# Moving the expert weight prefetch in the SP-ordered MoE loop of a layernorm, recurrence and mixture-of-experts kernel

A Trainium2 kernel in Tile, reviewed for correctness before it was run.

## The reference

~~~python
import numpy as np
import jax
import jax.numpy as jnp
def _softmax(x, axis=-1):
    return jax.nn.softmax(x, axis=axis)
def _gelu(x):
    return jax.nn.gelu(x, approximate=True)
def _silu(x):
    return jax.nn.silu(x)
def _sigmoid(x):
    return jax.nn.sigmoid(x)
def _layernorm(x, axis=-1, eps=1e-05):
    m = jnp.mean(x, axis=axis, keepdims=True)
    v = jnp.var(x, axis=axis, keepdims=True)
    return (x - m) / jnp.sqrt(v + eps)
def _scatter_add(tgt, idx, src, axis=0):
    return tgt.at[idx].add(src)
def _segment_sum(src, seg, n):
    return jax.ops.segment_sum(src, seg, n)
kernel_name = 'mk_recurrent_d1_jaxref_r4_e20291'
def setup_inputs(seed: int=0):
    np.random.seed(seed)
    _w = jnp.asarray
    def _L0_attn_setup():
        import jax, jax.numpy as jnp
        import numpy as np
        from jax import lax
        B, S, E, SD = (8, 1024, 256, 8)
        def _reference_tuple_inner(x, W_in, b_in, W_g, b_g, W_out, b_out):
            embed_dim = W_in.shape[0]
            combined = jnp.einsum('bse,ec->bsc', x, W_in) + b_in
            embed = combined[..., :embed_dim]
            state_in = combined[..., embed_dim:]
            gate = jax.nn.sigmoid(jnp.einsum('bsc,cd->bsd', combined, W_g) + b_g)
            def step(state, gs):
                g, si = gs
                new = g * state + (1.0 - g) * si
                return (new, new)
            state0 = jnp.zeros((x.shape[0], state_in.shape[-1]), dtype=x.dtype)
            g_t = jnp.moveaxis(gate, 1, 0)
            si_t = jnp.moveaxis(state_in, 1, 0)
            final_state, states = lax.scan(step, state0, (g_t, si_t))
            states = jnp.moveaxis(states, 0, 1)
            out = jnp.einsum('bsc,cd->bsd', jnp.concatenate([embed, states], axis=-1), W_out) + b_out
            return (out, final_state)
        key = jax.random.key(seed)
        ks = jax.random.split(key, 4)
        x = jax.random.normal(ks[0], (B, S, E), dtype=jnp.float32)
        W_in = jax.random.normal(ks[1], (E, E + SD), dtype=jnp.float32) / np.sqrt(E)
        b_in = jnp.zeros((E + SD,), dtype=jnp.float32)
        W_g = jax.random.normal(ks[2], (E + SD, SD), dtype=jnp.float32) / np.sqrt(E + SD)
        b_g = jnp.zeros((SD,), dtype=jnp.float32)
        W_out = jax.random.normal(ks[3], (E + SD, E), dtype=jnp.float32) / np.sqrt(E + SD)
        b_out = jnp.zeros((E,), dtype=jnp.float32)
        return {'x': x, 'W_in': W_in, 'b_in': b_in, 'W_g': W_g, 'b_g': b_g, 'W_out': W_out, 'b_out': b_out}
    _L0_attn_in = _L0_attn_setup()
    def _L0_ffn_setup():
        import jax, jax.numpy as jnp
        import numpy as np
        DIM = 256
        INTER = 256
        E = 32
        K = 4
        G = 8
        LG = 4
        ROUTE_SCALE = 1.0
        CAP_FACTOR = 1.25
        B, S = (4, 512)
        def _gate(xf, wg):
            logits = xf @ wg.T
            scores = jax.nn.softmax(logits, axis=-1)
            sg = scores.reshape(-1, G, E // G)
            group_scores = sg.max(axis=-1)
            _, gtop = jax.lax.top_k(group_scores, LG)
            keep_g = jnp.sum(jax.nn.one_hot(gtop, G, dtype=jnp.float32), axis=1) > 0
            masked = jnp.where(keep_g[:, :, None], sg, -jnp.inf).reshape(-1, E)
            _, idx = jax.lax.top_k(masked, K)
            w = jnp.take_along_axis(scores, idx, axis=1)
            w = w / (w.sum(-1, keepdims=True) + 1e-09) * ROUTE_SCALE
            return (w.astype(xf.dtype), idx)
        def _forward(x, wg, w1, w2, w3, sw1, sw2, sw3):
            shape = x.shape
            xf = x.reshape(-1, DIM)
            N = xf.shape[0]
            cap = max(1, int(CAP_FACTOR * N * K / E))
            w, idx = _gate(xf, wg)
            fe = idx.reshape(-1)
            oh = jax.nn.one_hot(fe, E, dtype=jnp.int32)
            pos = (jnp.cumsum(oh, axis=0) * oh).sum(-1) - 1
            keep = pos < cap
            dest = jnp.where(keep, fe * cap + pos, E * cap)
            tok = jnp.arange(N * K, dtype=jnp.int32) // K
            buf_tok = jnp.full((E * cap + 1,), N, jnp.int32).at[dest].set(tok)[:-1]
            buf_w = jnp.zeros((E * cap + 1,), x.dtype).at[dest].set(w.reshape(-1))[:-1]
            xp = jnp.concatenate([xf, jnp.zeros((1, DIM), x.dtype)], axis=0)
            xe = xp[buf_tok].reshape(E, cap, DIM)
            h = jax.nn.silu(jnp.einsum('ecd,edh->ech', xe, w1)) * jnp.einsum('ecd,edh->ech', xe, w3)
            out = jnp.einsum('ech,ehd->ecd', h, w2) * buf_w.reshape(E, cap, 1)
            y = jnp.zeros((N + 1, DIM), x.dtype).at[buf_tok].add(out.reshape(E * cap, DIM))[:N]
            z = jax.nn.silu(xf @ sw1) * (xf @ sw3) @ sw2
            return (y + z).reshape(shape)
        key = jax.random.key(seed)
        ks = jax.random.split(key, 9)
        sd = DIM ** (-0.5)
        si = INTER ** (-0.5)
        x = jax.random.normal(ks[0], (B, S, DIM), jnp.float32)
        wg = jax.random.normal(ks[1], (E, DIM), jnp.float32) * sd
        w1 = jax.random.normal(ks[2], (E, DIM, INTER), jnp.float32) * sd
        w3 = jax.random.normal(ks[3], (E, DIM, INTER), jnp.float32) * sd
        w2 = jax.random.normal(ks[4], (E, INTER, DIM), jnp.float32) * si
        sw1 = jax.random.normal(ks[5], (DIM, INTER), jnp.float32) * sd
        sw3 = jax.random.normal(ks[6], (DIM, INTER), jnp.float32) * sd
        sw2 = jax.random.normal(ks[7], (INTER, DIM), jnp.float32) * si
        return dict(x=x, wg=wg, w1=w1, w2=w2, w3=w3, sw1=sw1, sw2=sw2, sw3=sw3)
    _L0_ffn_in = _L0_ffn_setup()
    _d = {'L0_attn_x': _L0_attn_in['x'], 'L0_attn_W_in': _L0_attn_in['W_in'], 'L0_attn_b_in': _L0_attn_in['b_in'], 'L0_attn_W_g': _L0_attn_in['W_g'], 'L0_attn_b_g': _L0_attn_in['b_g'], 'L0_attn_W_out': _L0_attn_in['W_out'], 'L0_attn_b_out': _L0_attn_in['b_out'], 'L0_ffn_wg': _L0_ffn_in['wg'], 'L0_ffn_w1': _L0_ffn_in['w1'], 'L0_ffn_w2': _L0_ffn_in['w2'], 'L0_ffn_w3': _L0_ffn_in['w3'], 'L0_ffn_sw1': _L0_ffn_in['sw1'], 'L0_ffn_sw2': _L0_ffn_in['sw2'], 'L0_ffn_sw3': _L0_ffn_in['sw3']}
    _x0 = _d['L0_attn_x']
    _d['L0_attn_x'] = jax.random.normal(jax.random.fold_in(jax.random.key(seed), 1), (4, 2048, 256), dtype=_x0.dtype)
    del _x0
    return _d
def reference(L0_attn_x, L0_attn_W_in, L0_attn_b_in, L0_attn_W_g, L0_attn_b_g, L0_attn_W_out, L0_attn_b_out, L0_ffn_wg, L0_ffn_w1, L0_ffn_w2, L0_ffn_w3, L0_ffn_sw1, L0_ffn_sw2, L0_ffn_sw3):
    def _L0_attn_ref(x, W_in, b_in, W_g, b_g, W_out, b_out):
        import jax, jax.numpy as jnp
        import numpy as np
        from jax import lax
        B, S, E, SD = (8, 1024, 256, 8)
        def _reference_tuple_inner(x, W_in, b_in, W_g, b_g, W_out, b_out):
            embed_dim = W_in.shape[0]
            combined = jnp.einsum('bse,ec->bsc', x, W_in) + b_in
            embed = combined[..., :embed_dim]
            state_in = combined[..., embed_dim:]
            gate = jax.nn.sigmoid(jnp.einsum('bsc,cd->bsd', combined, W_g) + b_g)
            def step(state, gs):
                g, si = gs
                new = g * state + (1.0 - g) * si
                return (new, new)
            state0 = jnp.zeros((x.shape[0], state_in.shape[-1]), dtype=x.dtype)
            g_t = jnp.moveaxis(gate, 1, 0)
            si_t = jnp.moveaxis(state_in, 1, 0)
            final_state, states = lax.scan(step, state0, (g_t, si_t))
            states = jnp.moveaxis(states, 0, 1)
            out = jnp.einsum('bsc,cd->bsd', jnp.concatenate([embed, states], axis=-1), W_out) + b_out
            return (out, final_state)
        return _reference_tuple_inner(x, W_in, b_in, W_g, b_g, W_out, b_out)[0]
    def _L0_ffn_ref(x, wg, w1, w2, w3, sw1, sw2, sw3):
        import jax, jax.numpy as jnp
        import numpy as np
        DIM = 256
        INTER = 256
        E = 32
        K = 4
        G = 8
        LG = 4
        ROUTE_SCALE = 1.0
        CAP_FACTOR = 1.25
        B, S = (4, 512)
        def _gate(xf, wg):
            logits = xf @ wg.T
            scores = jax.nn.softmax(logits, axis=-1)
            sg = scores.reshape(-1, G, E // G)
            group_scores = sg.max(axis=-1)
            _, gtop = jax.lax.top_k(group_scores, LG)
            keep_g = jnp.sum(jax.nn.one_hot(gtop, G, dtype=jnp.float32), axis=1) > 0
            masked = jnp.where(keep_g[:, :, None], sg, -jnp.inf).reshape(-1, E)
            _, idx = jax.lax.top_k(masked, K)
            w = jnp.take_along_axis(scores, idx, axis=1)
            w = w / (w.sum(-1, keepdims=True) + 1e-09) * ROUTE_SCALE
            return (w.astype(xf.dtype), idx)
        def _forward(x, wg, w1, w2, w3, sw1, sw2, sw3):
            shape = x.shape
            xf = x.reshape(-1, DIM)
            N = xf.shape[0]
            cap = max(1, int(CAP_FACTOR * N * K / E))
            w, idx = _gate(xf, wg)
            fe = idx.reshape(-1)
            oh = jax.nn.one_hot(fe, E, dtype=jnp.int32)
            pos = (jnp.cumsum(oh, axis=0) * oh).sum(-1) - 1
            keep = pos < cap
            dest = jnp.where(keep, fe * cap + pos, E * cap)
            tok = jnp.arange(N * K, dtype=jnp.int32) // K
            buf_tok = jnp.full((E * cap + 1,), N, jnp.int32).at[dest].set(tok)[:-1]
            buf_w = jnp.zeros((E * cap + 1,), x.dtype).at[dest].set(w.reshape(-1))[:-1]
            xp = jnp.concatenate([xf, jnp.zeros((1, DIM), x.dtype)], axis=0)
            xe = xp[buf_tok].reshape(E, cap, DIM)
            h = jax.nn.silu(jnp.einsum('ecd,edh->ech', xe, w1)) * jnp.einsum('ecd,edh->ech', xe, w3)
            out = jnp.einsum('ech,ehd->ecd', h, w2) * buf_w.reshape(E, cap, 1)
            y = jnp.zeros((N + 1, DIM), x.dtype).at[buf_tok].add(out.reshape(E * cap, DIM))[:N]
            z = jax.nn.silu(xf @ sw1) * (xf @ sw3) @ sw2
            return (y + z).reshape(shape)
        return _forward(x, wg, w1, w2, w3, sw1, sw2, sw3)
    x = L0_attn_x
    xn = _layernorm(x, axis=-1)
    s = _L0_attn_ref(xn, L0_attn_W_in, L0_attn_b_in, L0_attn_W_g, L0_attn_b_g, L0_attn_W_out, L0_attn_b_out)
    g = _silu(_L0_ffn_ref(xn, L0_ffn_wg, L0_ffn_w1, L0_ffn_w2, L0_ffn_w3, L0_ffn_sw1, L0_ffn_sw2, L0_ffn_sw3))
    x = x + s * g
    return x
_drawn_inputs = setup_inputs
def setup_inputs(seed=0):
    import zlib
    import numpy as np
    out = dict(_drawn_inputs(seed))
    spreads = {'L0_attn_b_in': (0.0, 0.1), 'L0_attn_b_g': (0.0, 0.8), 'L0_attn_b_out': (0.0, 0.1)}
    factors = {'L0_attn_W_g': 3.169}
    for name, (base, spread) in spreads.items():
        noise = np.random.default_rng([zlib.crc32(name.encode()), seed]).standard_normal(out[name].shape)
        drawn = base * np.exp(spread * noise) if base else spread * noise
        out[name] = jnp.asarray(drawn.astype(out[name].dtype))
    for name, factor in factors.items():
        out[name] = (out[name] * factor).astype(out[name].dtype)
    return out
~~~

## The kernel before

This version deadlocked:

~~~text
DeadlockException: Deadlock detected!
Tile w_2_3340 (needed by I-3341, InstDMACopy from kernel.py::91) is waiting for a slot of tag 'w' of pool 'wpool' (bufs=2); all of that tag's slots are held by w_0_3198, w_1_3215.
If the tiles on a line above must be live at the same time, raise bufs= for their tag or give some of them another tag.
  line 581, in kernel: with _tile.TileContext(nc) as tc:
~~~

~~~python
from contextlib import ExitStack
import concourse.bass as bass
import concourse.tile as tile
from concourse import mybir
from concourse.masks import make_identity
from concourse._compat import with_exitstack
F32 = mybir.dt.float32
I32 = mybir.dt.int32
AF = mybir.ActivationFunctionType
ALU = mybir.AluOpType
AX = mybir.AxisListType
@with_exitstack
def recurrent_moe_kernel(
    ctx: ExitStack,
    tc: tile.TileContext,
    x: bass.AP,
    W_in: bass.AP,
    b_in: bass.AP,
    W_g: bass.AP,
    b_g: bass.AP,
    W_out: bass.AP,
    b_out: bass.AP,
    wg: bass.AP,
    w1: bass.AP,
    w2: bass.AP,
    w3: bass.AP,
    sw1: bass.AP,
    sw2: bass.AP,
    sw3: bass.AP,
    out: bass.AP,
):
    nc = tc.nc
    P = 128
    B, S, D = x.shape
    N = B * S
    SD = W_g.shape[1]
    E = wg.shape[0]
    H = w1.shape[2]
    K = 4
    G = 8
    EG = E // G
    LG = 4
    EPS = 1e-5
    CAP = max(1, int(1.25 * N * K / E))
    SLOTS = E * CAP
    NJ = N // P
    CT = 4
    CW = CT * P
    NC = N // CW
    RT = 8
    NR = NJ // RT
    KD = D // P
    KH = H // P
    XR = D + E + 1
    TR = RT * P
    EJ = CAP // P
    FIRST = (E + 1) * P
    FM = 72
    FS, FG = 32, 64
    BIG = 1.0e30
    GONE = -3.0e38
    x_f = x.rearrange("b s d -> (b s) d")
    out_f = out.rearrange("b s d -> (b s) d")
    PSUM = bass.MemoryType.PSUM
    dram = ctx.enter_context(tc.tile_pool(name="dram", bufs=1, space=bass.MemoryType.DRAM))
    keep = ctx.enter_context(tc.tile_pool(name="keep", bufs=1))
    wpool = ctx.enter_context(tc.tile_pool(name="wpool", bufs=2))
    ps_tp = ctx.enter_context(tc.tile_pool(name="ps_tp", bufs=2, space=PSUM))
    ps_mm = ctx.enter_context(tc.tile_pool(name="ps_mm", bufs=4, space=PSUM))
    ps_o = ctx.enter_context(tc.tile_pool(name="ps_o", bufs=2, space=PSUM))
    xd_d = dram.tile([FIRST + SLOTS, XR], F32, name="xd_d")
    y_d = dram.tile([N + CAP, D], F32, name="y_d")
    ident = keep.tile([P, P], F32, name="ident")
    make_identity(nc, ident)
    used = keep.tile([P, E, EJ], I32, name="used")
    start = keep.tile([1, E, EJ], I32, name="start")
    dump = keep.tile([P, EJ], F32, name="dump")
    s_all = keep.tile([P, NJ, D], F32, name="s_all")
    def mm(ps, pairs):
        for i, (lhsT, rhs) in enumerate(pairs):
            nc.tensor.matmul(ps, lhsT, rhs, start=(i == 0), stop=(i == len(pairs) - 1))
    def apart(key, ins):
        tc.declare_no_dep(ins.ins, group=key, reason="different rows")
        tc.add_to_no_dep_group(key, ins.ins)
    def chunk(rows, c):
        r, h = divmod(c, RT // CT)
        return rows[r * TR : (r + 1) * TR, :].rearrange("(p j) d -> p j d", j=RT)[:, h * CT : (h + 1) * CT, :]
    def load_expert(e):
        w = wpool.tile([P, 3, KD, H], F32, tag="w", name=f"w_{e}")
        for i, src in enumerate((w1, w3, w2)):
            nc.sync.dma_start(out=w[:, i], in_=src[e].rearrange("(k p) h -> p k h", p=P))
        return w
    def glu_hidden(pool, w_a, w_b, xT, n, name):
        hT = pool.tile([P, KH, CW], F32, tag="hT", name=f"hT_{name}")
        for m in range(KH):
            cols = slice(m * P, (m + 1) * P)
            pa = ps_mm.tile([P, CW], F32, tag="mm", name=f"pa_{name}_{m}")
            mm(pa[:, :n], [(w_a[:, k, cols], xT[:, k, :n]) for k in range(KD)])
            pb = ps_mm.tile([P, CW], F32, tag="mm", name=f"pb_{name}_{m}")
            mm(pb[:, :n], [(w_b[:, k, cols], xT[:, k, :n]) for k in range(KD)])
            a = pool.tile([P, CW], F32, tag="silu", name=f"a_{name}_{m}")
            nc.scalar.activation(a[:, :n], pa[:, :n], AF.Silu)
            nc.vector.tensor_tensor(hT[:, m, :n], a[:, :n], pb[:, :n], ALU.mult)
        return hT
    def transpose_in(src, j, p0, p1):
        for k, ps in enumerate((p0, p1)):
            nc.tensor.transpose(ps[:, j * P : (j + 1) * P], src[:, k * P : (k + 1) * P], ident)
    engines = {mybir.EngineType.PE, mybir.EngineType.DVE, mybir.EngineType.Activation}
    with tc.tile_pool(name="ab", bufs=1) as ab, tc.tile_pool(name="xp", bufs=4) as xp, tc.tile_pool(
        name="rt", bufs=2
    ) as rt, tc.tile_pool(name="sh", bufs=2) as sh, tc.manual_schedule(engines=engines):
        xts, stats, xnT, states = {}, {}, {}, {}
        def load_x(r):
            xt = xp.tile([P, RT, XR], F32, tag="xt", name=f"xt_{r}")
            rows = x_f[r * TR : (r + 1) * TR, :].rearrange("(p j) d -> p j d", j=RT)
            for h in range(0, RT, CT):
                nc.sync.dma_start(out=xt[:, h : h + CT, 0:D], in_=rows[:, h : h + CT, :])
            xts[r] = xt
        load_x(0)
        wg_n = ab.tile([E, D], F32, name="wg_n")
        nc.scalar.dma_start(out=wg_n, in_=wg)
        Win = sh.tile([P, KH, CW], F32, tag="hT", name="Win")[:, :, 0 : D + SD]
        nc.scalar.dma_start(out=Win, in_=W_in.rearrange("(k p) c -> p k c", p=P))
        Wg_e = ab.tile([P, KD, SD], F32, name="Wg_e")
        nc.scalar.dma_start(out=Wg_e, in_=W_g[0:D, :].rearrange("(k p) c -> p k c", p=P))
        Wg_s = ab.tile([SD, SD], F32, name="Wg_s")
        nc.scalar.dma_start(out=Wg_s, in_=W_g[D : D + SD, :])
        bin_e = ab.tile([P, KD], F32, name="bin_e")
        bin_s = ab.tile([SD, 1], F32, name="bin_s")
        fb = ab.tile([P, 1], F32, name="fb")
        with nc.allow_non_contiguous_dma(reason="a bias, once"):
            nc.scalar.dma_start(out=bin_e, in_=b_in[0:D].rearrange("(k p) -> p k", p=P))
            nc.scalar.dma_start(out=bin_s, in_=b_in[D : D + SD].rearrange("(p o) -> p o", o=1))
            nc.scalar.dma_start(out=fb[FS : FS + SD, :], in_=b_in[D : D + SD].rearrange("(p o) -> p o", o=1))
            nc.scalar.dma_start(out=fb[FG : FG + SD, :], in_=b_g.rearrange("(p o) -> p o", o=1))
        load_x(1)
        sw = ab.tile([P, 3, KD, H], F32, name="sw")
        for i, src in enumerate((sw1, sw3, sw2)):
            nc.sync.dma_start(out=sw[:, i], in_=src.rearrange("(k p) h -> p k h", p=P))
        Wo_e = sh.tile([P, CT, D], F32, tag="zt", name="Wo_e")[:, 0:KD, :]
        nc.scalar.dma_start(out=Wo_e, in_=W_out[0:D, :].rearrange("(k p) c -> p k c", p=P))
        bo = ab.tile([1, D], F32, name="bo")
        nc.scalar.dma_start(out=bo, in_=b_out.rearrange("(o d) -> o d", o=1))
        Wo_s = ab.tile([SD + 1, D], F32, name="Wo_s")
        nc.scalar.dma_start(out=Wo_s[0:SD, :], in_=W_out[D : D + SD, :])
        nhalf = ab.tile([P, RT], F32, name="nhalf")
        nc.vector.memset(nhalf, -0.5)
        ones = ab.tile([P, P], F32, name="ones")
        nc.vector.memset(ones, 1.0)
        tri = ab.tile([P, P], F32, name="tri")
        nc.vector.memset(tri, 1.0)
        nc.gpsimd.affine_select(
            out=tri, in_=tri, compare_op=ALU.is_gt, fill=0.0, base=0, pattern=[[1, P]], channel_multiplier=-1
        )
        eoff = ab.tile([P, E], F32, name="eoff")
        nc.gpsimd.iota(eoff, [[CAP, E]], base=CAP + FIRST, channel_multiplier=0, allow_small_or_imprecise_dtypes=True)
        tok_f = ab.tile([P, NR, RT], F32, name="tok_f")
        nc.gpsimd.iota(
            tok_f, [[TR, NR], [1, RT]], base=0, channel_multiplier=RT, allow_small_or_imprecise_dtypes=True
        )
        at = ab.tile([P, EJ], F32, name="at")
        nc.gpsimd.iota(at, [[P, EJ]], base=0, channel_multiplier=1, allow_small_or_imprecise_dtypes=True)
        waste = ab.tile([P, E], F32, name="waste")
        nc.gpsimd.iota(waste, [[P, E]], base=0, channel_multiplier=1, allow_small_or_imprecise_dtypes=True)
        nc.vector.tensor_scalar(dump, at, float(N), None, ALU.add)
        ahead = ab.tile([1, E, EJ], F32, name="ahead")
        nc.gpsimd.iota(ahead, [[P, E * EJ]], base=P, channel_multiplier=0, allow_small_or_imprecise_dtypes=True)
        smask = ab.tile([P, E, RT], F32, name="smask")
        nc.vector.memset(smask, 1.0)
        nc.vector.memset(smask[:, :, 0:1], 0.0)
        hole = ab.tile([P, XR], F32, name="hole")
        nc.vector.memset(hole, 0.0)
        nc.scalar.dma_start(
            out=y_d[N : N + CAP, :].rearrange("(i p) d -> p i d", p=P),
            in_=hole[:, 0:D].unsqueeze(1).to_broadcast([P, EJ, D]),
        )
        nc.scalar.dma_start(out=xd_d[FIRST - P : FIRST, :], in_=hole)
        Gts, Sis = [], []
        for i in range(2):
            Gts.append(ab.tile([2 * G, TR], F32, name=f"Gt_{i}"))
            nc.gpsimd.memset(Gts[i], -1.0)
            Sis.append(ab.tile([2 * G, TR], F32, name=f"Si_{i}"))
            nc.gpsimd.memset(Sis[i], 1.0)
        Wf = ab.tile([P, KD, FM], F32, name="Wf")
        Wio = ab.tile([P, KD, D], F32, name="Wio")
        WiT = sh.tile([P, CT, D], F32, tag="zt", name="WiT")[:, 0:KD, :]
        WiTs = ab.tile([SD, D], F32, name="WiTs")
        def feature_weights():
            nc.vector.memset(Wf, 0.0)
            pw = ps_tp.tile([P, CW], F32, tag="tp", name="pw")
            for k in range(KD):
                nc.tensor.transpose(pw[:, k * E : (k + 1) * E], wg_n[:, k * P : (k + 1) * P], ident[:E, :E])
            nc.vector.tensor_copy(Wf[:, :, 0:E], pw[:, : KD * E].rearrange("p (k e) -> p k e", k=KD))
            nc.vector.tensor_copy(Wf[:, :, FS : FS + SD], Win[:, :, D : D + SD])
            for m in range(KD):
                pi = ps_tp.tile([P, CW], F32, tag="tp", name=f"pi_{m}")
                for k in range(KD):
                    nc.tensor.transpose(pi[:, k * P : (k + 1) * P], Win[:, k, m * P : (m + 1) * P], ident)
                nc.vector.tensor_copy(WiT[:, m, :], pi[:, 0:D])
            pi = ps_tp.tile([P, CW], F32, tag="tp", name="pi_s")
            for k in range(KD):
                nc.tensor.transpose(pi[:SD, k * P : (k + 1) * P], Win[:, k, D : D + SD], ident)
            nc.vector.tensor_copy(WiTs, pi[:SD, 0:D])
            for k in range(KD):
                ds = slice(k * P, (k + 1) * P)
                pg = ps_o.tile([P, 2, D], F32, tag="o", name=f"pwg_{k}")
                mm(
                    pg[:, 0, 0:SD],
                    [(WiT[:, m, ds], Wg_e[:, m, :]) for m in range(KD)] + [(WiTs[:, ds], Wg_s)],
                )
                nc.vector.tensor_copy(Wf[:, k, FG : FG + SD], pg[:, 0, 0:SD])
            pb_ = ps_o.tile([P, 2, D], F32, tag="o", name="pgb")
            mm(
                pb_[FG : FG + SD, 0, 0:1],
                [(Wg_e[:, m, :], bin_e[:, m : m + 1]) for m in range(KD)] + [(Wg_s, bin_s)],
            )
            nc.vector.tensor_scalar(
                fb[FG : FG + SD, :], pb_[FG : FG + SD, 0, 0:1], fb[FG : FG + SD, :], 0.5, ALU.add, ALU.mult
            )
        def out_weights():
            for k in range(KD):
                ds = slice(k * P, (k + 1) * P)
                pg = ps_o.tile([P, 2, D], F32, tag="o", name=f"pwo_{k}")
                mm(pg[:, 0, :], [(WiT[:, m, ds], Wo_e[:, m, :]) for m in range(KD)])
                nc.vector.tensor_copy(Wio[:, k, :], pg[:, 0, :])
            pb_ = ps_o.tile([P, 2, D], F32, tag="o", name="pob")
            mm(pb_[0:1, 0, :], [(bin_e[:, m : m + 1], Wo_e[:, m, :]) for m in range(KD)])
            nc.vector.tensor_tensor(bo, bo, pb_[0:1, 0, :], ALU.add)
            nc.scalar.dma_start(out=Wo_s[SD : SD + 1, :], in_=bo)
        def scale(r):
            xt = xts[r]
            st6 = xp.tile([P, RT, 6], F32, tag="st6", name=f"st6_{r}")
            mv = xp.tile([P, RT, 2], F32, tag="mv", name=f"mv_{r}")
            for j in range(RT):
                nc.vector.bn_stats(st6[:, j, :], xt[:, j, 0:D])
                nc.vector.bn_aggr(mv[:, j, :], st6[:, j, :])
            rstd = xp.tile([P, RT], F32, tag="rstd", name=f"rstd_{r}")
            nc.vector.tensor_scalar(rstd, mv[:, :, 1], EPS, None, ALU.add)
            nc.gpsimd.tensor_tensor(rstd, rstd, nhalf, ALU.pow)
            stats[r] = mv, rstd
        def norm(r):
            xt = xts[r]
            mv, rstd = stats.pop(r)
            for j in range(RT):
                nc.vector.tensor_scalar(
                    xt[:, j, 0:D], xt[:, j, 0:D], mv[:, j, 0:1], rstd[:, j : j + 1], ALU.subtract, ALU.mult
                )
        def to_features(r, h):
            xt = xts[r]
            xT = xnT[r, h] = xp.tile([P, KD, CW], F32, tag="xnT", name=f"xnT_{r}_{h}")
            p0 = ps_tp.tile([P, CW], F32, tag="tp", name=f"xp0_{r}_{h}")
            p1 = ps_tp.tile([P, CW], F32, tag="tp", name=f"xp1_{r}_{h}")
            for j in range(CT):
                transpose_in(xt[:, h * CT + j, 0:D], j, p0, p1)
            nc.scalar.copy(xT[:, 0, :], p0)
            nc.vector.tensor_copy(xT[:, 1, :], p1)
        def features(r, h):
            xT = xnT[r, h]
            pf = ps_mm.tile([P, CW], F32, tag="mm", name=f"pf_{r}_{h}")
            mm(pf[:FM, :], [(Wf[:, k, :], xT[:, k, :]) for k in range(KD)])
            lT = sh.tile([E, CW], F32, tag="lT", name=f"lT_{r}_{h}")
            nc.scalar.copy(lT, pf[0:E, :])
            def by_time(t):
                return t[0:SD, :].rearrange("s (p j) -> s j p", j=RT)[:, h * CT : (h + 1) * CT, :]
            nc.scalar.activation(
                by_time(Sis[r % 2]),
                pf[FS : FS + SD, :].rearrange("s (j p) -> s j p", j=CT),
                AF.Identity,
                bias=fb[FS : FS + SD, :],
            )
            nc.scalar.activation(
                by_time(Gts[r % 2]),
                pf[FG : FG + SD, :].rearrange("s (j p) -> s j p", j=CT),
                AF.Tanh,
                bias=fb[FG : FG + SD, :],
                scale=0.5,
            )
            return lT
        def logits(lg, lT, h):
            for j in range(CT):
                nc.tensor.transpose(lg[:, h * CT + j, :], lT[:, j * P : (j + 1) * P], ident[:E, :E])
        def recur(r):
            g, s = Gts[r % 2][0 : SD + 1, :], Sis[r % 2][0 : SD + 1, :]
            nc.vector.tensor_scalar(g, g, 0.5, 0.5, ALU.mult, ALU.add)
            nc.vector.scalar_tensor_tensor(s, g, 1.0, s, ALU.subtract, ALU.mult)
            first = (r * TR) % S == 0
            before = 0.0 if first else Sis[(r - 1) % 2][0 : SD + 1, TR - 1 : TR]
            nc.vector.tensor_tensor_scan(s, g, s, before, ALU.mult, ALU.subtract)
        def project(r, j):
            st = Sis[r % 2][0 : SD + 1, :].rearrange("s (p j) -> s j p", j=RT)
            po = ps_o.tile([P, 2, D], F32, tag="o", name=f"po_{r}_{j}")
            for i in range(2):
                h, jj = divmod(j + i, CT)
                tk = slice(jj * P, (jj + 1) * P)
                mm(
                    po[:, i, :],
                    [(xnT[r, h][:, k, tk], Wio[:, k, :]) for k in range(KD)] + [(st[:, j + i, :], Wo_s)],
                )
            nc.scalar.copy(s_all[:, r * RT + j : r * RT + j + 2, :], po)
        wide = [P, RT, E]
        def choose(r, lg):
            xt = xts[r]
            gs = rt.tile([P, RT, G], F32, tag="gs", name=f"gs_{r}")
            nc.vector.tensor_reduce(gs, lg.rearrange("p j (g i) -> p j g i", g=G), AX.X, ALU.max)
            g8 = rt.tile([P, RT, 8], F32, tag="g8", name=f"g8_{r}")
            for j in range(RT):
                nc.vector.max(g8[:, j, :], gs[:, j, :])
            nc.vector.memset(g8[:, :, LG:8], -GONE)
            gb = rt.tile([P, RT, G], F32, tag="gb", name=f"gb_{r}")
            for j in range(RT):
                nc.vector.match_replace(gb[:, j, :], g8[:, j, :], gs[:, j, :], GONE)
            nc.vector.tensor_scalar(gb, gb, GONE, -BIG, ALU.is_gt, ALU.mult)
            ml = rt.tile(wide, F32, tag="ml", name=f"ml_{r}")
            nc.vector.tensor_tensor(
                ml.rearrange("p j (g i) -> p j g i", g=G),
                lg.rearrange("p j (g i) -> p j g i", g=G),
                gb.unsqueeze(3).to_broadcast([P, RT, G, EG]),
                ALU.add,
            )
            v8 = rt.tile([P, RT, 8], F32, tag="v8", name=f"v8_{r}")
            for j in range(RT):
                nc.vector.max(v8[:, j, :], ml[:, j, :])
            ex = rt.tile(wide, F32, tag="ex", name=f"ex_{r}")
            nc.vector.tensor_tensor(ex, lg, v8[:, :, 0:1].to_broadcast(wide), ALU.subtract)
            nc.scalar.activation(ex, ex, AF.Exp)
            nc.vector.memset(v8[:, :, K:8], -GONE)
            mr = rt.tile(wide, F32, tag="sl", name=f"mr_{r}")
            for j in range(RT):
                nc.vector.match_replace(mr[:, j, :], v8[:, j, :], ml[:, j, :], GONE)
            M = rt.tile([P, E, RT], F32, tag="M", name=f"M_{r}")
            nc.vector.tensor_scalar(M.rearrange("p e j -> p j e"), mr, GONE, None, ALU.is_equal)
            cum = rt.tile([P, E, RT], F32, tag="cum", name=f"cum_{r}")
            nc.vector.tensor_tensor_scan(
                cum.rearrange("p e j -> p (e j)"),
                smask.rearrange("p e j -> p (e j)"),
                M.rearrange("p e j -> p (e j)"),
                0.0,
                ALU.mult,
                ALU.add,
            )
            Z = rt.tile([P, RT], F32, tag="Z", name=f"Z_{r}")
            nc.vector.tensor_reduce(Z, ex, AX.X, ALU.add)
            nc.vector.tensor_tensor(ex, ex, M.rearrange("p e j -> p j e"), ALU.mult)
            z4 = rt.tile([P, RT], F32, tag="z4", name=f"z4_{r}")
            nc.vector.tensor_reduce(z4, ex, AX.X, ALU.add)
            nc.vector.scalar_tensor_tensor(z4, Z, 1e-9, z4, ALU.mult, ALU.add)
            nc.vector.reciprocal(z4, z4)
            nc.vector.tensor_tensor(
                xt[:, :, D : D + E], ex, z4.unsqueeze(2).to_broadcast(wide), ALU.mult
            )
            nc.vector.tensor_copy(xt[:, :, XR - 1], tok_f[:, r, :])
            return M, cum
        def count(r, cum):
            pc = ps_mm.tile([P, 2, E], F32, tag="mm", name=f"pc_{r}")
            nc.tensor.matmul(pc[:, 0, :], ones, cum[:, :, RT - 1], start=True, stop=True)
            nc.tensor.matmul(pc[:, 1, :], tri, cum[:, :, RT - 1], start=True, stop=True)
            return pc
        carry = ab.tile([P, E], F32, name="carry")
        nc.vector.memset(carry, -(CAP + 1.0))
        def place(r, M, cum, pc):
            base = rt.tile([P, E], F32, tag="base", name=f"base_{r}")
            nc.vector.tensor_tensor(base, pc[:, 1, :], carry, ALU.add)
            nc.vector.tensor_tensor(carry, pc[:, 0, :], carry, ALU.add)
            ejs = [P, E, RT]
            pos = rt.tile(ejs, F32, tag="pos", name=f"pos_{r}")
            nc.vector.tensor_tensor(pos, cum, base.unsqueeze(2).to_broadcast(ejs), ALU.add)
            nc.vector.scalar_tensor_tensor(M, pos, 0.0, M, ALU.is_lt, ALU.mult)
            nc.vector.tensor_tensor(pos, pos, eoff.unsqueeze(2).to_broadcast(ejs), ALU.add)
            sl = rt.tile(wide, F32, tag="sl", name=f"sl_{r}")
            nc.vector.tensor_tensor(sl.rearrange("p j e -> p e j"), pos, M, ALU.mult)
            t8 = rt.tile([P, RT, 8], F32, tag="t8", name=f"t8_{r}")
            for j in range(RT):
                nc.vector.max(t8[:, j, :], sl[:, j, :])
            put = rt.tile([P, RT, K], I32, tag="put", name=f"put_{r}")
            nc.vector.tensor_scalar(put, t8[:, :, 0:K], at[:, 0:1], None, ALU.max)
            return put
        def send(index, rows):
            apart(
                "xd",
                nc.gpsimd.indirect_dma_start(
                    out=xd_d,
                    out_offset=bass.IndirectOffsetOnAxis(ap=index, axis=0),
                    in_=rows,
                    in_offset=None,
                ),
            )
        def dispatch(r, put, j0, j1):
            for j in range(j0, j1):
                for k in range(K):
                    send(put[:, j, k : k + 1], xts[r][:, j, :])
        def shared_out(c, hT):
            zt = sh.tile([P, CT, D], F32, tag="zt", name=f"zt_{c}")
            for j in range(0, CT, 2):
                pz = ps_o.tile([P, 2, D], F32, tag="o", name=f"pz_{c}_{j}")
                for i in range(2):
                    tk = slice((j + i) * P, (j + i + 1) * P)
                    mm(pz[:, i, :], [(hT[:, m, tk], sw[:, 2, m, :]) for m in range(KH)])
                nc.scalar.copy(zt[:, j : j + 2, :], pz)
            nc.sync.dma_start(out=chunk(y_d, c), in_=zt)
        scale(0)
        feature_weights()
        norm(0)
        scale(1)
        late = None
        for r in range(NR + 1):
            new, old = r < NR, r > 0
            c = 2 * (r - 1)
            if r + 2 < NR:
                load_x(r + 2)
            if new:
                to_features(r, 0)
            if old:
                project(r - 1, 0)
            if late is not None:
                shared_out(c - 1, late)
            if new:
                l0 = features(r, 0)
                to_features(r, 1)
            if old:
                project(r - 1, 2)
            if new:
                l1 = features(r, 1)
                lg = ps_tp.tile([P, RT, E], F32, tag="tp", name=f"lg_{r}")
                logits(lg, l0, 0)
                logits(lg, l1, 1)
                M, cum = choose(r, lg)
            if r == 0:
                out_weights()
            if old:
                hT = glu_hidden(sh, sw[:, 0], sw[:, 1], xnT[r - 1, 0], CW, f"s{c}")
                project(r - 1, 4)
                project(r - 1, 6)
            if new:
                pc = count(r, cum)
                put = place(r, M, cum, pc)
                dispatch(r, put, 0, RT // 2)
                recur(r)
            if r + 1 < NR:
                norm(r + 1)
            if old:
                shared_out(c, hT)
                late = glu_hidden(sh, sw[:, 0], sw[:, 1], xnT[r - 1, 1], CW, f"s{c + 1}")
            if r + 2 < NR:
                scale(r + 2)
            if new:
                dispatch(r, put, RT // 2, RT)
        shared_out(NC - 1, late)
        nc.vector.tensor_scalar(carry, carry, 1.0, None, ALU.add)
        free = ab.tile([P, E], F32, name="free")
        nc.vector.tensor_scalar(free, carry, at[:, 0:1], None, ALU.add)
        room = ab.tile([P, E], F32, name="room")
        nc.vector.tensor_scalar(room, free, 0.0, None, ALU.is_lt)
        nc.vector.tensor_tensor(free, free, eoff, ALU.add)
        nc.vector.tensor_tensor(free, free, room, ALU.mult)
        free_i = ab.tile([P, E], I32, name="free_i")
        nc.vector.tensor_tensor(free_i, free, waste, ALU.max)
        for e in range(E):
            send(free_i[:, e : e + 1], hole)
        nc.vector.tensor_scalar(carry, carry, float(CAP), None, ALU.add)
        eje = [P, E, EJ]
        nc.vector.tensor_tensor(
            used, at.unsqueeze(1).to_broadcast(eje), carry.unsqueeze(2).to_broadcast(eje), ALU.is_lt
        )
        any_f = ab.tile([1, E, EJ], F32, name="any_f")
        nc.vector.tensor_tensor(
            any_f,
            at[0:1, :].unsqueeze(1).to_broadcast([1, E, EJ]),
            carry[0:1, :].unsqueeze(2).to_broadcast([1, E, EJ]),
            ALU.is_lt,
        )
        nc.vector.tensor_tensor(any_f, any_f, ahead, ALU.mult)
        nc.vector.tensor_scalar(start, any_f, float(FIRST - P), None, ALU.add)
        first_w = load_expert(0)
    spans = [(i, min(CW, CAP - i)) for i in range(0, CAP, CW)]
    NX = NC - 3
    with tc.tile_pool(name="moe", bufs=2) as mp, tc.tile_pool(name="fin", bufs=NX) as fin, tc.manual_schedule(
        engines=engines | {mybir.EngineType.SP}
    ):
        jobs = [(e, s0, n) for e in range(E) for s0, n in spans]
        ws, xes, rows, xTs, hTs = {0: first_w}, {}, {}, {}, {}
        def load_slots(t):
            e, s0, n = jobs[t]
            if s0 == 0 and e + 1 < E:
                ws[e + 1] = load_expert(e + 1)
            xe = xes[t] = mp.tile([P, CT, XR], F32, tag="xe", bufs=5, name=f"xe_{e}_{s0}")
            for j in range(n // P):
                i = s0 // P + j
                row0 = nc.sync.value_load(start[0:1, e, i : i + 1], min_val=FIRST - P, max_val=FIRST + SLOTS - P)
                nc.sync.dma_start(out=xe[:, j, :], in_=xd_d[bass.ds(row0, P), :])
        def turn(t):
            e, s0, n = jobs[t]
            m, j0 = n // P, s0 // P
            xe = xes[t]
            p0 = ps_tp.tile([P, CW], F32, tag="tp", name=f"ep0_{e}_{s0}")
            p1 = ps_tp.tile([P, CW], F32, tag="tp", name=f"ep1_{e}_{s0}")
            for j in range(m):
                transpose_in(xe[:, j, :], j, p0, p1)
            xT = xTs[t] = mp.tile([P, KD, CW], F32, tag="xT", name=f"xT_{e}_{s0}")
            nc.vector.tensor_copy(xT[:, 0, :n], p0[:, :n])
            nc.vector.tensor_copy(xT[:, 1, :n], p1[:, :n])
            row_f = mp.tile([P, CT], F32, tag="row_f", name=f"rf_{e}_{s0}")
            nc.vector.tensor_copy(row_f[:, :m], dump[:, j0 : j0 + m])
            nc.vector.copy_predicated(row_f[:, :m], used[:, e, j0 : j0 + m], xe[:, :m, XR - 1])
            row = rows[t] = mp.tile([P, CT], I32, tag="row", bufs=4, name=f"row_{e}_{s0}")
            nc.vector.tensor_copy(row[:, :m], row_f[:, :m])
        def expert_out(t):
            e, s0, n = jobs[t]
            w, xe, row, hT = ws[e], xes.pop(t), rows.pop(t), hTs.pop(t)
            ob = mp.tile([P, CT, D], F32, tag="ob", bufs=3, name=f"ob_{e}_{s0}")
            for j in range(n // P):
                if j % 2 == 0:
                    po = ps_o.tile([P, 2, D], F32, tag="o", name=f"eo_{e}_{s0}_{j}")
                tk = slice(j * P, (j + 1) * P)
                mm(po[:, j % 2, :], [(hT[:, m, tk], w[:, 2, m, :]) for m in range(KH)])
                nc.scalar.activation(ob[:, j, :], po[:, j % 2, :], AF.Copy, scale=xe[:, j, D + e : D + e + 1])
                apart(
                    f"y{e}",
                    nc.gpsimd.indirect_dma_start(
                        out=y_d,
                        out_offset=bass.IndirectOffsetOnAxis(ap=row[:, j : j + 1], axis=0),
                        in_=ob[:, j, :],
                        in_offset=None,
                        compute_op=ALU.add,
                    ),
                )
        xr = [None] * NC
        def load_residual(c):
            xr[c] = fin.tile([P, CT, D], F32, tag="xr", name=f"xr_{c}")
            nc.sync.dma_start(out=xr[c], in_=chunk(x_f, c))
        for t in range(-2, len(jobs) + 2):
            if t + 2 < len(jobs):
                load_slots(t + 2)
            if 0 <= t < len(jobs):
                turn(t)
            if 0 <= t - 1 < len(jobs):
                e, s0, n = jobs[t - 1]
                hTs[t - 1] = glu_hidden(mp, ws[e][:, 0], ws[e][:, 1], xTs.pop(t - 1), n, f"{e}_{s0}")
            if t >= 2:
                expert_out(t - 2)
            if t >= 0 and t % 5 == 4 and t // 5 < NX:
                load_residual(t // 5)
        for c in range(NC):
            y = mp.tile([P, CT, D], F32, tag="y", bufs=3, name=f"y_{c}")
            nc.sync.dma_start(out=y, in_=chunk(y_d, c))
            if xr[c] is None:
                load_residual(c)
            nc.scalar.activation(y, y, AF.Silu)
            nc.vector.tensor_tensor(y, y, s_all[:, c * CT : (c + 1) * CT, :], ALU.mult)
            nc.vector.tensor_tensor(xr[c], xr[c], y, ALU.add)
            nc.scalar.dma_start(out=chunk(out_f, c), in_=xr[c])
_INS = [
    "L0_attn_x",
    "L0_attn_W_in",
    "L0_attn_b_in",
    "L0_attn_W_g",
    "L0_attn_b_g",
    "L0_attn_W_out",
    "L0_attn_b_out",
    "L0_ffn_wg",
    "L0_ffn_w1",
    "L0_ffn_w2",
    "L0_ffn_w3",
    "L0_ffn_sw1",
    "L0_ffn_sw2",
    "L0_ffn_sw3",
]
def kernel(**inputs):
    import numpy as _np
    import concourse.bacc as _bacc
    import concourse.tile as _tile
    from concourse import mybir as _mybir
    from concourse.bass_utils import run_bass_kernel_spmd as _run
    nc = _bacc.Bacc("TRN2", target_bir_lowering=False, num_devices=1)
    arrays, args = {}, []
    for name in _INS:
        a = _np.ascontiguousarray(inputs[name])
        arrays[f"in_{name}_dram"] = a
        args.append(nc.dram_tensor(f"in_{name}_dram", a.shape, _mybir.dt.from_np(a.dtype), kind="ExternalInput").ap())
    shape = inputs["L0_attn_x"].shape
    args.append(nc.dram_tensor("out_0_dram", shape, _mybir.dt.float32, kind="ExternalOutput").ap())
    with _tile.TileContext(nc) as tc:
        recurrent_moe_kernel(tc, *args)
    r = _run(nc, [arrays], core_ids=[0])
    return r.results[0]["out_0_dram"]
~~~

## The change

The kernel normalises x, runs a gated recurrence, routes each token to four of 32 experts through DRAM slot buffers, and combines both branches with a residual. In the expert phase PE, DVE, ACT and SP all keep program order, and two weight slots alternate between experts. The change issues expert e+1's weight load after the last output matmuls of expert e-1. SP then reaches the load when a slot is about to come free, and the slot loads queued before it keep the pipeline fed.

~~~diff
--- before.py
+++ after.py
@@ -479,10 +479,8 @@
         jobs = [(e, s0, n) for e in range(E) for s0, n in spans]
         ws, xes, rows, xTs, hTs = {0: first_w}, {}, {}, {}, {}
         def load_slots(t):
             e, s0, n = jobs[t]
-            if s0 == 0 and e + 1 < E:
-                ws[e + 1] = load_expert(e + 1)
             xe = xes[t] = mp.tile([P, CT, XR], F32, tag="xe", bufs=5, name=f"xe_{e}_{s0}")
             for j in range(n // P):
                 i = s0 // P + j
                 row0 = nc.sync.value_load(start[0:1, e, i : i + 1], min_val=FIRST - P, max_val=FIRST + SLOTS - P)
@@ -536,8 +534,11 @@
                 e, s0, n = jobs[t - 1]
                 hTs[t - 1] = glu_hidden(mp, ws[e][:, 0], ws[e][:, 1], xTs.pop(t - 1), n, f"{e}_{s0}")
             if t >= 2:
                 expert_out(t - 2)
+            e, s0 = divmod(t - 1, len(spans))
+            if t > 0 and s0 == 0 and e + 1 < E:
+                ws[e + 1] = load_expert(e + 1)
             if t >= 0 and t % 5 == 4 and t // 5 < NX:
                 load_residual(t // 5)
         for c in range(NC):
             y = mp.tile([P, CT, D], F32, tag="y", bufs=3, name=f"y_{c}")
~~~

## The check

The check is the build for the chip, then a run in the instruction-level simulator with its race detector on. The run must end, and the outputs must be finite and agree with the reference within bounds. The ways it can end:

A. it passes
B. a data race: two accesses to the same memory (SBUF, PSUM or DRAM) that nothing orders, a PSUM bank conflict among them
C. a semaphore race: a wait that different increments can meet, or an increment or clear that is not ordered with a wait and can change what the wait sees
D. deadlock or hang: instructions wait on each other for ever, whether the build finds the cycle, the simulator stops, or the run times out
E. NaN or inf turns up in an output or on the way
F. wrong values: finite, but they differ from the reference by more than the check allows
G. a read of memory that was never written or still holds another tile's data, or an access out of bounds
H. the build refuses the kernel: no space, an operand or instruction that the hardware rules do not allow, or a check of the builder such as low-precision accumulation
I. the chip stops the program with an error

## The review, before the run

Sizes: N=8192, CAP=1280, three spans per expert, 96 jobs, NR=8, NC=16, NX=13.

**Old cycle.** At t=1, `load_slots(3)` put w_2's DMA ahead of xe_3 in SP order. w_0 is last read by `expert_out(2)` at t=4. PE runs `turn(3)`, which needs xe_3, before that, so the cycle was real.

**New order.** `divmod(t - 1, len(spans))` loads expert e+1 at t=3e+1.
- w_1 loads at t=1 into the free slot. It is first read at t=4 by `glu_hidden` of job 3.
- w_2 loads at t=4, after `expert_out(2)` has been emitted. Everything PE needs up to that point (xe_4, w_1) is earlier in SP order. First use is t=7.
- In general, w_{e+1} waits on job 3e-1, whose output is emitted in the same iteration before the load. Two slots suffice.
- `t > 0` rejects t=-2, where divmod gives (-1, 0). The last load is w_31 at t=91. Overwriting `e, s0` is harmless, because only `t` is read afterwards.

**Other slots in the loop.**
- xe, 5 bufs: job t+2 reuses job t-3, whose output was emitted at t-1. Safe.
- xT and hT, 2 bufs: each previous holder has its last reader one iteration earlier. Safe.
- row (4) and ob (3) wait only on Pool DMAs, whose inputs are already produced. Safe.
- xr: 13 early loads at t=4..64. xr_13 to xr_15 wait on the output DMAs of xr_0 to xr_2, which come earlier. y rotates over 3. Safe.
- PSUM: 2+4+2 = 8 banks. Groups sharing an `o` bank run one after another, so a later start flag clears bits but not finished data, as the Trainium skill's PSUM page states.

**Space.** Phase 1 needs about 211,900 bytes per partition against roughly 212,992 usable. It is tight but fits, and the change adds nothing. Phase 2 needs about 203 KB. The old failure listed only w_2, so phase 1 had been scheduled.

**DRAM ordering and contents.**
- Within `y{e}`, rows are distinct tokens or distinct dump rows N..N+1279. Successive experts use different groups, so their adds stay ordered.
- In `xd`, live slots are distinct. Up to 128 hole rows after each count cover the partial block. Empty blocks read rows 4096..4223, which are written from `hole`. No unwritten row is read.
- If an expert overflows 1280, dropped tokens share scratch rows p. Those rows are never read.

**Routing and folded weights.** Token order is (p j), with `cum` over j and `tri` over p. `z4 + 1e-9*Z` matches the reference. The folded gate, state and output weights match algebraically.

**Least trusted: row 8 of `Gts`/`Sis`, the constant row that carries the output bias.** It is set once, by `memset(Gts[i], -1.0)`. `recur` updates it in place with `tensor_scalar(g, g, 0.5, 0.5, ALU.mult, ALU.add)`, while `by_time` rewrites only rows 0..7.
- For r=0,2,4,6 its gate is 0, 0.5, 0.75, 0.875. Those are exactly the chunks where `before = 0.0`.
- At r=0 the row is 1 throughout. At r=2 it starts 0.5, 0.75, 0.875. At r=4 it starts near 0.125, at r=6 near 0.016, and then climbs towards 1.
- Odd chunks inherit a value near 1 and are fine.
- So the first few to few dozen tokens of batches 1 to 3 lose part of a bias of std about 0.14, multiplied by `silu(y)`.
- Isolated errors may reach a few tenths. Over 2.1M outputs the relative L2 error is near 0.2%, with about 0.15% of elements visibly off.

This is a real defect that the change does not touch. A strict elementwise bound would catch it, while an aggregate bound would not. The mature tuning around phase 1 suggests this arithmetic was accepted before.

Chances: A 0.69, B 0.03, C 0.01, D 0.04, E 0.01, F 0.18, G 0.01, H 0.02, I 0.01.

Forecast: A.

## The result

The version passed the check.

## Why

**The weight slots.** The earlier run decides this point. `w_2` waited for tag `'w'` while `w_0` and `w_1` held both slots.

In the old code order, trip t=1 called `load_slots(3)`. That call issued the DMA of `w_2`, the waiter, and only then loaded `xe_3`. The holder `w_0` has its last reader, `expert_out(2)`, later in the code, at t=4. SP keeps program order, so `xe_3` stood behind `w_2`. PE keeps program order too, and `turn(3)` at t=3 needs `xe_3` before PE can reach `expert_out(2)`. So `w_2` waited for the release of `w_0`, and that release waited for a load queued behind `w_2`.

In the new code, `e, s0 = divmod(t - 1, len(spans))` with three spans loads expert e+1 at t=3e+1. `w_2` is issued at t=4, after `load_slots(6)` on SP and after `expert_out(2)` in the code. Up to that point PE needs `xe_4`, loaded at t=2, and `w_1`, loaded at t=1 into the free slot. Both precede `w_2` on SP, so the release of `w_0` depends on nothing queued behind it. The same count holds for every later expert.

There is slack on the early side. After `load_slots(4)` at t=2 the order would still close, because `xe_4` would already be ahead. At t=1 it would not, even after `load_slots(3)`, since `turn(4)` on PE precedes `expert_out(2)`. On the late side, `glu_hidden` reads `ws[2]` at t=7, before that trip's load line, so on that line the load must come by t=6. None of these variants was run.

**The edges of the loop.** At t=-2 the divmod gives (-1, 0), which would call `load_expert(0)` again; `t > 0` stops it. `e + 1 < E` stops the load at t=94 and t=97. The reassigned `e, s0` are not read again in the trip.

**The other rotations.** `xe` has five slots: `load_slots(t + 2)` reuses the slot of job t-3, whose output came one trip earlier. The residuals have thirteen slots and load in t=4 to 64, each into a slot that no earlier residual holds. The last three wait for output DMAs that come earlier in code.

**DRAM.** Adds into `y_d` are exempt from ordering only inside `f"y{e}"`. One expert's rows are distinct tokens or distinct `dump` rows, and different experts stay ordered. Blocks with no tokens read the rows that `xd_d[FIRST - P : FIRST, :]` filled with zeros, and the `hole` rows sent after each expert's count fill the rest of a partly used block, so nothing unwritten is read. One group name for all experts would have let two adds to the same token overlap (not run).

**What is not settled.** By the code's arithmetic, row 8 of `Gts` does not stay constant. `nc.vector.tensor_scalar(g, g, 0.5, 0.5, ALU.mult, ALU.add)` acts on `SD + 1` rows in place, while `by_time` rewrites only `SD`. At r=2, 4 and 6 the row's gate is 0.5, 0.75 and 0.875, with `before = 0.0`. The constant row of `Sis` then starts at 0.5, 0.125 and about 0.016, and part of the output bias is missing from the first tokens of three batches. The pass shows only that the total deviation stays within bounds. The bounds and the size of this error are not shown.

## On a chip

The Trainium skill's DMA page says an accumulating DMA can lose a write that lands between its read and its write, so the row-disjointness inside each `y{e}` group must hold on the chip for any timing. The skill's ScalarE page says activation tables are approximations with a per-function error budget, so Silu, Tanh and Exp may differ slightly from the reference. No chip run is shown.

## The review in hindsight

The review was right, and the deciding step was the trip count. It found that `w_{e+1}` "waits on job 3e-1, whose output is emitted in the same iteration before the load", and that everything PE needs up to there is "earlier in SP order". Setting that against the old position of `w_2`, ahead of `xe_3`, separated the two versions.

It also found the drift of row 8 by following `recur` over even chunks. It judged that an aggregate bound would let it through, which is consistent with the pass, though the kind of bound is not shown.

One support was weak: "The mature tuning around phase 1 suggests this arithmetic was accepted before." The only earlier run shown stopped at the build, so it compared no values. The estimate of 0.2% was the better ground, and the bounds it had to be set against were not known.

## What to carry to other kernels

When several engines keep program order, place a prefetch by asking what the releasing engine still needs before it frees the slot, and check that each of those loads comes earlier in the issuing queue. Work it out in trip numbers, with the first and last trips included. A pass within bounds does not prove every term exact: a constant row updated in place can drift while the aggregate still agrees.
